# A change to a kernel

A Trainium2 kernel in Tile for eight cores. Each change is traced through the code before it is run; then its result is given, and at the end why.

## The inputs

From the reference program:

~~~python
kernel_name = 'mk_adj_resnorm_d1_adj_r2_9a4d7a'
_drawn_inputs = setup_float32
def setup_float32(seed: int=0):
    np.random.seed(seed)
    _w = jnp.asarray
    def _rec_inputs():
        import jax
        import jax.numpy as jnp
        _gk = jax.random.key(0)
        x = -0.0005207 + 1.001 * jax.random.normal(jax.random.fold_in(_gk, 1), (8, 1024, 64), jnp.float32)
        _a = jax.random.bernoulli(jax.random.fold_in(_gk, 2), 0.0078125, (1024, 1024))
        _a = jnp.logical_or(_a, jnp.swapaxes(_a, -1, -2))
        _a = jnp.logical_or(_a, jnp.eye(1024, dtype=bool))
        _af = _a.astype(jnp.float32)
        _af = _af * jax.random.uniform(jax.random.fold_in(_gk, 3), (1024, 1024), jnp.float32, 0.05, 1)
        adj = _af
        return (x, adj)
    x, adj = _rec_inputs()
    def _L0_gnn_setup():
        import jax, jax.numpy as jnp
        import numpy as np
        B, N, C_IN, C_OUT = (16, 1024, 64, 64)
        key = jax.random.key(0)
        ks = jax.random.split(key, 7)
        scale = 1.0 / np.sqrt(C_IN)
        return {'x': jax.random.normal(ks[0], (B, N, C_IN), dtype=jnp.float32), 'adj': jax.random.uniform(ks[1], (N, N), dtype=jnp.float32), 'Wq': jax.random.normal(ks[2], (C_OUT, C_IN), dtype=jnp.float32) * scale, 'bq': jax.random.normal(ks[3], (C_OUT,), dtype=jnp.float32) * scale, 'Wk': jax.random.normal(ks[4], (C_OUT, C_IN), dtype=jnp.float32) * scale, 'bk': jax.random.normal(ks[5], (C_OUT,), dtype=jnp.float32) * scale, 'Wv': jax.random.normal(ks[6], (C_OUT, C_IN), dtype=jnp.float32) * scale}
    _L0_gnn_all = _L0_gnn_setup()
    _L0_gnn_in = {k: v for k, v in _L0_gnn_all.items() if k in ('Wq', 'bq', 'Wk', 'bk', 'Wv')}
    del _L0_gnn_all
    return {'x': x, 'adj': adj, 'L0_gnn_Wq': _L0_gnn_in['Wq'], 'L0_gnn_bq': _L0_gnn_in['bq'], 'L0_gnn_Wk': _L0_gnn_in['Wk'], 'L0_gnn_bk': _L0_gnn_in['bk'], 'L0_gnn_Wv': _L0_gnn_in['Wv']}
def setup_float32(seed=0):
    import zlib
    import numpy as np
    out = dict(_drawn_inputs(seed))
    spreads = {}
    factors = {}
    for name, (base, spread) in spreads.items():
        noise = np.random.default_rng([zlib.crc32(name.encode()), seed]).standard_normal(out[name].shape)
        drawn = base * np.exp(spread * noise) if base else spread * noise
        out[name] = jnp.asarray(drawn.astype(out[name].dtype))
    for name, factor in factors.items():
        out[name] = (out[name] * factor).astype(out[name].dtype)
    return out
def setup_inputs():
    return {k: jnp.asarray(v).astype(jnp.bfloat16) for k, v in setup_float32(0).items()}
~~~

## The kernel

This version passes the check below.

~~~python
from contextlib import ExitStack
from concourse import bass, mybir
from concourse.replica_groups import get_dma_mask_from_physical, logical_to_physical_core_id
from concourse.libnrt import PhysicalAddress
BF = mybir.dt.bfloat16
F32 = mybir.dt.float32
ALU = mybir.AluOpType
ACT = mybir.ActivationFunctionType
AX = mybir.AxisListType
ENG = mybir.EngineType
def input_shard_spec():
    return {}
def route_to_rank0(arm):
    dst = logical_to_physical_core_id(arm.logical - arm.logical % 8)
    return PhysicalAddress.from_phys(dst), get_dma_mask_from_physical(arm.pa.phys, dst)
def batch_of(rank):
    return 2 * (rank % 4) + rank // 4
SLOTS = [slice(1, 4), slice(4, 7, 2), slice(5, 8, 2)]
def group_of(batch):
    return [batch in range(8)[slots] for slots in SLOTS].index(True)
def kernel(tc, ins, outs):
    nc = tc.nc
    LIMIT = 1e30
    ROOT = (float.fromhex("0x1.9ep-12"), (64e-5 ** 0.5) / 64 - float.fromhex("0x1.9ep-12"))
    VECTOR_SUMS = (0, 1, 4, 5)
    out = outs[0]
    x, adj = ins["x"], ins["adj"]
    wq_d, wk_d, wv_d, bk_d = (ins["L0_gnn_" + n] for n in ("Wq", "Wk", "Wv", "bk"))
    groups = [list(range(8))]
    with (
        tc.sbuf_pool(name="sb", bufs=1) as sb,
        tc.psum_pool(name="ps_m", bufs=2) as ps_m,
        tc.psum_pool(name="ps_b", bufs=1) as ps_b,
        ExitStack() as upper,
    ):
        ps_a = upper.enter_context(tc.psum_pool(name="ps_a", bufs=2))
        turn = [0]
        def wide(shape, dt, name):
            turn[0] += 1
            return (ps_b if turn[0] % 3 == 1 else ps_a).tile(shape, dt, tag="S", name=name)
        xb = sb.tile([128, 8, 64], BF, name="xb")
        adjr = sb.tile([128, 1024], BF, name="adjr")
        X = sb.tile([128, 8, 8, 64], BF, name="X")
        w = sb.tile([128, 3, 64], BF, name="w")
        bk = sb.tile([128, 1], BF, name="bk")
        nc.scalar.dma_start(out=w[0:64, 1], in_=wq_d[:, :])
        adj_v = adj.rearrange("(p r) k -> r p k", r=8)
        for arm in tc.SwitchCoreId([ENG.SP], n=128):
            rank = arm.logical % 8
            nc.sync.dma_start(out=xb[:], in_=x[batch_of(rank)].rearrange("(p t) c -> p t c", t=8))
            nc.sync.dma_start(out=w[0:64, 0], in_=wk_d[:, :])
            nc.sync.dma_start(out=bk[0:64], in_=bk_d[:].unsqueeze(1))
            nc.sync.dma_start(out=adjr[:], in_=adj_v[rank])
        xv = x.rearrange("b (p t) c -> p b t c", t=8)
        for r0, r1 in ((0, 4), (4, 6), (6, 8)):
            nc.sync.dma_start(out=X[:, r0:r1], in_=xv[:, batch_of(r0):batch_of(r1 - 1) + 1:2])
        ident = sb.tile([128, 128], BF, name="ident")
        nc.gpsimd.memset(ident[:], 0.0)
        nc.gpsimd.affine_select(out=ident[:], in_=ident[:], compare_op=ALU.not_equal, fill=1.0,
                                base=0, pattern=[[-1, 128]], channel_multiplier=1)
        cen = sb.tile([64, 64], BF, name="cen")
        nc.gpsimd.memset(cen[:], -1.0 / 64)
        nc.gpsimd.affine_select(out=cen[:], in_=cen[:], compare_op=ALU.not_equal, fill=63.0 / 64,
                                base=0, pattern=[[-1, 64]], channel_multiplier=1)
        cen2 = sb.tile([128, 128], BF, name="cen2")
        nc.gpsimd.memset(cen2[:], 0.0)
        nc.gpsimd.memset(cen2[0:64, 0:64], -1.0 / 64)
        nc.gpsimd.memset(cen2[64:128, 64:128], -1.0 / 64)
        nc.gpsimd.affine_select(out=cen2[:], in_=cen2[:], compare_op=ALU.not_equal, fill=63.0 / 64,
                                base=0, pattern=[[-1, 128]], channel_multiplier=1)
        sq = [sb.tile([128, 4, 65], F32, name=f"sq{h}") for h in range(2)]
        nc.gpsimd.dma_start(out=w[0:64, 2], in_=wv_d[:, :])
        wvc = sb.tile([128, 128], BF, name="wvc")
        nc.gpsimd.memset(wvc[:], 0.0)
        warm = sb.tile([128, 512], BF, name="warm")
        ones = sb.tile([128, 128], BF, name="ones")
        nc.gpsimd.memset(ones[:], 1.0)
        root = sb.tile([128, 2], BF, name="root")
        nc.gpsimd.memset(root[0:64], ROOT[0])
        nc.gpsimd.memset(root[64:128], ROOT[1])
        M = sb.tile([128, 128], BF, name="M")
        gb = sb.tile([128, 1], F32, name="gb")
        xT = sb.tile([128, 512], BF, name="xT")
        gT = sb.tile([128, 1024], BF, name="gT")
        aT = sb.tile([128, 8, 128], BF, name="aT")
        tsend = sb.tile([128, 8, 64], BF, name="tsend")
        tT = sb.tile([128, 2, 128], BF, name="tT")
        td = sb.tile([128, 4, 64], BF, name="td")
        flat = [sb.tile([128, 256], F32, name=f"flat{h}") for h in range(2)]
        trecv = sb.tile([128, 8, 64], BF, name="trecv")
        P = sb.tile([128, 8, 1024], BF, name="P")
        nmax = sb.tile([128, 8], F32, name="nmax")
        rsum = sb.tile([128, 8], F32, name="rsum")
        rinv = sb.tile([128, 8], F32, name="rinv")
        ts = sb.tile([128, 8, 64], BF, name="ts")
        copy = sb.tile([128, 1024], BF, name="copy")
        junk = sb.tile([128, 1024], BF, name="junk")
        S = {}
        def scores(r):
            if r not in S:
                S[r] = wide([128, 1024], F32, "S")
            at = 128 * (0, 1, 4, 5, 2, 3, 6, 7)[r]
            for h in range(2):
                rows = slice(64 * h, 64 * h + 64)
                nc.tensor.matmul(S[r][:, 512 * h:512 * h + 512], lhsT=gT[rows, at:at + 128], rhs=xT[rows, :],
                                 start=True, stop=True)
        def rowmax(r):
            nc.vector.tensor_reduce(nmax[:, r:r + 1], S[r][:, 0:128], axis=AX.X, op=ALU.max, negate=True)
        def exps(r):
            nc.scalar.activation(P[:, r], S[r][:], ACT.Exp, bias=nmax[:, r:r + 1],
                                 accum_out=None if r in VECTOR_SUMS else rsum[:, r:r + 1])
        def rowsum(r):
            nc.vector.tensor_scalar(out=junk[:], in0=P[:, r], scalar1=1.0, scalar2=0.0, op0=ALU.mult, op1=ALU.add,
                                    accum_out=rsum[:, r:r + 1])
        def scale(eng, r):
            eng.tensor_scalar(out=ts[:, r], in0=trecv[:, r], scalar1=rinv[:, r:r + 1], scalar2=None, op0=ALU.mult)
        def norm(eng, r0, r1):
            nc.vector.reciprocal(rinv[:, r0:r1], rsum[:, r0:r1])
            for r in range(r0, r1):
                scale(eng, r)
        def pv(r, last=3, lhs=ts, rhs=None):
            for h in range(2):
                nc.tensor.matmul(U[64 * h:64 * h + 64, :], lhsT=lhs[:, r], rhs=(P[:, r] if rhs is None else rhs)[:, 512 * h:512 * h + 512],
                                 start=r == 0, stop=r == last)
        with tc.manual_schedule(engines={ENG.PE, ENG.Activation, ENG.DVE}):
            nc.scalar.preload_act_table_set("natural_log_exp_and_others")
            nc.vector.memset(warm[:], 0.0)
            pz = ps_m.tile([128, 512], F32, tag="m", name="pz")
            def fill(dst, n, cols=512):
                for _ in range(n):
                    nc.tensor.matmul(dst[:, 0:cols], lhsT=warm[:, 0:128], rhs=warm[:, 0:cols], start=True, stop=True)
            fill(pz[:], 4)
            fill(pz[:], 1, 256)
            px = [wide([128, 2, 512], BF, f"px{i}") for i in range(2)]
            def transpose_x(i):
                for t in range(4):
                    half = slice(64 * (t // 2), 64 * (t // 2) + 64)
                    nc.tensor.transpose(px[i][half, 0, 128 * (t % 2):128 * (t % 2) + 128], xb[:, 4 * i + t], ident[:])
                nc.vector.tensor_copy(out=xT[:, 256 * i:256 * i + 256], in_=px[i][:, 0, 0:256])
            transpose_x(0)
            pm = wide([128, 2, 512], F32, "pm")
            for h in range(2):
                half = slice(64 * h, 64 * h + 64)
                nc.tensor.matmul(pm[half, 0, 0:64], lhsT=w[0:64, 0], rhs=w[0:64, 1], start=True, stop=True)
            nc.scalar.copy(M[:].rearrange("p (a b) -> p a b", a=2), pm[:, 0, 0:64].unsqueeze(1).broadcast_to([128, 2, 64]))
            transpose_x(1)
            for h in range(2):
                half = slice(64 * h, 64 * h + 64)
                nc.tensor.matmul(pm[half, 1, 0:1], lhsT=w[0:64, 1], rhs=bk[0:64], start=True, stop=True)
            nc.scalar.copy(gb[:], pm[:, 1, 0:1])
            pg0 = ps_m.tile([128, 512], F32, tag="m", name="pg0")
            nc.tensor.matmul(pg0[:, 0:128], lhsT=M[0:64, :], rhs=xT[0:64, 0:128], start=True, stop=True)
            nc.vector.tensor_scalar(out=gT[:, 0:128], in0=pg0[:, 0:128], scalar1=gb[:], scalar2=None, op0=ALU.add)
            pg = [wide([128, 512], F32, f"pg{i + 1}") for i in range(2)]
            nc.tensor.matmul(pg[0][:, 0:384], lhsT=M[0:64, :], rhs=xT[0:64, 128:512], start=True, stop=True)
            nc.tensor.matmul(pg[1][:], lhsT=M[64:128, :], rhs=xT[64:128, :], start=True, stop=True)
            nc.vector.tensor_scalar(out=gT[:, 128:512], in0=pg[0][:, 0:384], scalar1=gb[:], scalar2=None, op0=ALU.add)
            nc.scalar.activation(gT[:, 512:1024], pg[1][:], ACT.Identity, bias=gb[:])
            nc.tensor.matmul(pg0[:, 128:256], lhsT=gT[0:64, 0:128], rhs=xT[0:64, 0:128], start=True, stop=True)
            nc.vector.tensor_reduce(nmax[:, 0:1], pg0[:, 128:256], axis=AX.X, op=ALU.max, negate=True)
            scores(0)
            ad = adjr[:].rearrange("p (q t) -> p t q", t=8)
            pa = []
            def transpose_adj(i):
                pa.append(ps_m.tile([128, 4, 128], BF, tag="m", name=f"pa{i}"))
                for t in range(4):
                    nc.tensor.transpose(pa[i][:, t], ad[:, 4 * i + t], ident[:])
            exps(0)
            scores(1)
            rowmax(1)
            scores(2)
            exps(1)
            transpose_adj(0)
            rowmax(2)
            rowsum(0)
            nc.vector.tensor_copy(out=aT[:, 0:4], in_=pa[0][:])
            transpose_adj(1)
            nc.vector.tensor_copy(out=aT[:, 4:8], in_=pa[1][:])
            pt = [ps_m.tile([128, 512], F32, tag="m", name=f"pt{i}") for i in range(2)]
            part = [slice(0, 6), slice(6, 8)]
            def tmat(i):
                for t in range(8):
                    nc.tensor.matmul(pt[i][:, 0:64 * (part[i].stop - part[i].start)], lhsT=aT[:, t], rhs=X[:, part[i], t, :],
                                     start=t == 0, stop=t == 7)
            def evacuate_t(i):
                nc.vector.tensor_copy(out=tsend[:, part[i]].rearrange("p r f -> p (r f)"),
                                      in_=pt[i][:, 0:64 * (part[i].stop - part[i].start)])
            scores(3)
            rowmax(3)
            exps(2)
            scores(4)
            rowsum(1)
            rowmax(4)
            exps(3)
            tmat(0)
            nc.vector.reciprocal(rinv[:, 0:1], rsum[:, 0:1])
            nc.vector.tensor_scalar(out=copy[:], in0=P[:, 0], scalar1=rinv[:, 0:1], scalar2=None, op0=ALU.mult)
            evacuate_t(0)
            scores(5)
            rowmax(5)
            tmat(1)
            evacuate_t(1)
            with tc.collective(replica_groups=groups, shared_outs=[trecv[:]], sems=1) as cc:
                inc = cc.remote_dma_broadcast_einops(trecv[:], tsend[:], remote_sem=cc.sems[0],
                                                     rearrange="R P S F -> S P R F")
                cc.wait_inc(cc.sems[0], inc, acquire=[trecv[:]])
            pw = ps_m.tile([128, 512], F32, tag="m", name="pw")
            for h in range(2):
                half = slice(64 * h, 64 * h + 64)
                nc.tensor.matmul(pw[half, 0:64], lhsT=w[0:64, 2], rhs=cen[:], start=True, stop=True)
            tt = ps_m.tile([128, 1024], BF, tag="m", name="tt")
            U = ps_m.tile([128, 512], F32, tag="m", name="U")
            tp = ps_m.tile([128, 4, 64], F32, tag="m", name="tp")
            halves = [slice(0, 64), slice(64, 128)]
            def token(h, g):
                return po[h][g // 3][:, 65 * (g % 3):65 * (g % 3) + 65]
            def three(h):
                return po[h][0][:, 0:195].rearrange("p (g f) -> p g f", g=3)
            def places(h, c, rows=slice(0, 128)):
                if c == 0:
                    return [(three(h)[rows, 0:3:2], slice(0, 128))]
                return [(three(h)[rows, 1:2], slice(0, 64)), (po[h][1][rows, 0:65].unsqueeze(1), slice(64, 128))]
            def residual(h):
                for c in range(2):
                    at = 128 * (2 * h + c)
                    for half in halves:
                        for o, cols in places(h, c, half):
                            first = c == 0 or cols.start > 0
                            nc.tensor.matmul(o[:, :, 0:64], lhsT=xT[:, at + half.start:at + half.stop], rhs=cen2[:, cols],
                                             start=first, stop=False, skip_group_check=True)
                            nc.tensor.matmul(o[:, :, 64], lhsT=ones[:, half], rhs=root[:, 0:(cols.stop - cols.start) // 64], start=False, stop=False, skip_group_check=True)
            for half in halves:
                nc.vector.tensor_copy(out=wvc[half, half], in_=pw[half, 0:64])
            scores(6)
            rowmax(6)
            exps(4)
            nc.vector.reciprocal(rinv[:, 1:4], rsum[:, 1:4])
            exps(5)
            scores(7)
            rowmax(7)
            exps(6)
            rowsum(4)
            upper.close()
            ps_o = upper.enter_context(tc.psum_pool(name="ps_o", bufs=1, reuse_waits="tile"))
            po = [[ps_o.tile([128, 512], F32, tag=f"po{h}{k}", name=f"po{h}{k}") for k in range(2)] for h in range(2)]
            residual(0)
            for j in range(2):
                for i in range(2):
                    nc.tensor.transpose(tt[halves[i], 128 * j:128 * j + 128], trecv[:, 4 + 2 * j + i], ident[:])
            scale(nc.vector, 1)
            scale(nc.gpsimd, 2)
            scale(nc.gpsimd, 3)
            nc.vector.reciprocal(rinv[:, 4:5], rsum[:, 4:5])
            nc.vector.tensor_copy(out=tT[:].rearrange("p j m -> p (j m)"), in_=tt[:, 0:256])
            pv(0, lhs=trecv, rhs=copy)
            pv(1)
            for j in range(2):
                for half in halves:
                    nc.tensor.matmul(tp[half, 2 * j:2 * j + 2].rearrange("p r f -> p (r f)"), lhsT=tT[:, j, half], rhs=wvc[:], start=True, stop=True)
            pv(2)
            pv(3)
            residual(1)
            exps(7)
            def direct(r, h, banks=(0, 1)):
                for g in [g for k in banks for g in ((0, 2, 1), (3,))[k]]:
                    n = 512 * (g // 2) + 128 * (2 * h + g % 2)
                    nc.tensor.matmul(token(h, g)[:, 0:64], lhsT=P[:, r, n:n + 128], rhs=td[:, r - 4], start=False, stop=False, skip_group_check=True)
            def project(h, banks=(0, 1)):
                for c in range(2):
                    for o, cols in places(h, c):
                        if cols.start // 64 not in banks:
                            continue
                        nc.tensor.matmul(o[:, :, 0:64], lhsT=uT[h][:, 128 * c:128 * c + 128], rhs=wvc[:, cols],
                                         start=False, stop=False, skip_group_check=True)
            uT = [sb.tile([128, 256], BF, name=f"uT{h}") for h in range(2)]
            def scale_direct(r0, r1):
                nc.vector.tensor_tensor(out=td[:, r0 - 4:r1 - 4], in0=tp[:, r0 - 4:r1 - 4],
                                        in1=rinv[:, r0:r1].unsqueeze(2).broadcast_to([128, r1 - r0, 64]), op=ALU.mult)
            rowsum(5)
            scale_direct(4, 5)
            for r in (6, 5):
                nc.vector.reciprocal(rinv[:, r:r + 1], rsum[:, r:r + 1])
            for r in (6, 5):
                scale_direct(r, r + 1)
            for r in (4, 6, 5):
                direct(r, 0)
            for h in range(2):
                nc.scalar.copy(uT[h][:], U[:, 256 * h:256 * h + 256])
            project(0)
            fine = sb.tile([128, 8], BF, name="fine")
            count = sb.tile([1, 1], mybir.dt.int32, name="count")
            safe = ps_b.tile([128, 1024], F32, tag="S", name="safe")
            nc.vector.reciprocal(rinv[:, 7:8], rsum[:, 7:8])
            nc.vector.tensor_scalar(out=fine[:], in0=rsum[:], scalar1=LIMIT, scalar2=None, op0=ALU.is_le)
            nc.vector.tensor_scalar(out=td[:, 3], in0=tp[:, 3], scalar1=rinv[:, 7:8], scalar2=None, op0=ALU.mult)
            direct(7, 0)
            nc.tensor.matmul(safe[:, 0:8], lhsT=ones[:], rhs=fine[:], start=True, stop=True)
            for k in (1, 0):
                for r in range(4, 7):
                    direct(r, 1, (k,))
                project(1, (k,))
                direct(7, 1, (k,))
            every = sb.tile([128, 2, 8, 256], BF, name="every")
            yo = [sb.tile([128, 256], BF, name=f"yo{h}") for h in range(2)]
            z = [sb.tile([128, 65], F32, name=f"z{h}") for h in range(2)]
            var = [sb.tile([128, 4], F32, name=f"var{h}") for h in range(2)]
            lnv = [sb.tile([128, 4], F32, name=f"lnv{h}") for h in range(2)]
            rstd = [sb.tile([128, 4], F32, name=f"rstd{h}") for h in range(2)]
            ov = out.rearrange("b (p h t) c -> h p b (t c)", h=2, t=4)
            with tc.collective(replica_groups=groups, shared_outs=[every[:]], sems=6) as cc:
                def square_vector(h):
                    nc.vector.tensor_copy(out=z[h][:], in_=token(h, 3))
                    nc.vector.scalar_tensor_tensor(out=sq[h][:, 3], in0=z[h][:], scalar=1.0 / 64, in1=z[h][:], op0=ALU.mult, op1=ALU.mult,
                                                   accum_out=var[h][:, 3:4])
                def square_scalar(h, g, add=True):
                    nc.scalar.activation(sq[h][:, g], token(h, g), ACT.Square, scale=0.125, accum_out=var[h][:, g:g + 1] if add else None)
                def log(h):
                    nc.scalar.activation(lnv[h][:], var[h][:], ACT.Ln)
                def rsqrt(h):
                    nc.scalar.activation(rstd[h][:], lnv[h][:], ACT.Exp, scale=-0.5)
                def scaled(eng, h, n, src):
                    eng.tensor_tensor(out=yo[h][:, 0:64 * n].rearrange("p (g f) -> p g f", f=64), in0=src,
                                      in1=rstd[h][:, 0:n].unsqueeze(2).broadcast_to([128, n, 64]), op=ALU.mult)
                def output(h):
                    scaled(nc.vector, h, 3, three(h)[:, :, 0:64])
                    nc.scalar.activation(yo[h][:, 192:256], token(h, 3)[:, 0:64], ACT.Copy, scale=rstd[h][:, 3:4])
                for g in range(3):
                    square_scalar(0, g)
                square_vector(0)
                nc.vector.tensor_reduce(count[:], safe[0:1, 0:8], axis=AX.X, op=ALU.min)
                log(0)
                square_vector(1)
                square_scalar(1, 0, add=False)
                nc.vector.tensor_reduce(var[1][:, 0:1], sq[1][:, 0], axis=AX.X, op=ALU.add)
                rsqrt(0)
                square_scalar(1, 1)
                output(0)
                square_scalar(1, 2)
                log(1)
                rsqrt(1)
                output(1)
                ok = nc.values_load(count[:], engines=[ENG.PE, ENG.Activation, ENG.Pool, ENG.DVE])
                with tc.If(ok < 128):
                    for r in range(8):
                        S[r] = safe
                        scores(r)
                        nc.vector.tensor_reduce(nmax[:, r:r + 1], safe[:], axis=AX.X, op=ALU.max, negate=True)
                        exps(r)
                        if r in VECTOR_SUMS:
                            rowsum(r)
                        norm(nc.vector, r, r + 1)
                        pv(r, last=7)
                    for h in range(2):
                        nc.scalar.copy(uT[h][:], U[:, 256 * h:256 * h + 256])
                        residual(h)
                        project(h)
                        for g in range(4):
                            square_scalar(h, g)
                        log(h)
                        rsqrt(h)
                        nc.vector.tensor_copy(out=flat[h][:, 0:192].rearrange("p (g f) -> p g f", f=64), in_=three(h)[:, :, 0:64])
                        nc.vector.tensor_copy(out=flat[h][:, 192:256], in_=token(h, 3)[:, 0:64])
                        scaled(nc.gpsimd, h, 4, flat[h][:].rearrange("p (g f) -> p g f", f=64))
                for arm in tc.SwitchCoreId([ENG.Pool, ENG.SP], n=128):
                    rank = arm.logical % 8
                    if not rank:
                        cc.wait_entry_barrier(synchronizes=[every[:]])
                    if rank:
                        pa0, mask = route_to_rank0(arm)
                        b = batch_of(rank)
                        for h in range(2):
                            cc.remote_dma(every[:, h, b], yo[h][:], remote_sem=cc.sems[3 * h + group_of(b)],
                                          pid=pa0.pnc, routing_id=pa0.rid, dma_engine_mask=mask)
                    else:
                        for h in range(2):
                            nc.sync.dma_start(out=ov[h][:, 0], in_=yo[h][:])
                        for h in range(2):
                            for k, slots in enumerate(SLOTS):
                                n_inc = 0
                                for s in range(1, 8):
                                    if group_of(batch_of(s)) == k:
                                        a = logical_to_physical_core_id(arm.logical + s)
                                        n_inc += get_dma_mask_from_physical(a, arm.pa.phys).bit_count()
                                cc.wait_inc(cc.sems[3 * h + k], n_inc, acquire=[every[:, h, slots]])
                                nc.sync.dma_start(out=ov[h][:, slots], in_=every[:, h, slots])
~~~

## The check

Each version is built for the chip and then run in the instruction-level simulator with its race detector on. The run must end, and the outputs must be finite and agree with the reference within bounds. A version can fail by a data race, a semaphore race, a deadlock, NaN or inf, wrong values, a read of memory that it has not written, or a refusal by the build. The simulator fills memory that was never written with NaN and refuses most reads of bytes that still belong to an earlier tile. Tile gives a tile its slot at its first write; tiles of one tag take their slots in the order in which the code first writes them, while other ready work may be reordered; a deadlock over slots is found when the kernel is built. The race detector takes semaphore waits and drains, with what follows from them, as order. Queue order serves between TensorE's matmuls and transposes, except in the row-tile case below; on another engine it does not order a compute instruction's write after an earlier compute instruction's read, whatever the distance. It also counts as data races, when nothing orders them, two engines on one PSUM bank and 32-partition quadrant, reads included; two matmuls from different row tiles of one tiling mode into one bank and quadrant; and two Pool instructions in which different Q7 cores both read or both write the same 16 partitions, the cores being counted from each operand's start partition. A wait on an engine's compute instruction covers its earlier compute instructions. Most reads of SBUF or PSUM bytes last written under another tensor's name are refused, padding included.

## Change 1, to the kernel above

~~~diff
--- before.py
+++ after.py
@@ -75,6 +75,8 @@
         warm = sb.tile([128, 512], BF, name="warm")
         ones = sb.tile([128, 128], BF, name="ones")
         nc.gpsimd.memset(ones[:], 1.0)
+        unit = sb.tile([128, 1], F32, name="unit")
+        nc.gpsimd.memset(unit[:], 1.0)
         root = sb.tile([128, 2], BF, name="root")
         nc.gpsimd.memset(root[0:64], ROOT[0])
         nc.gpsimd.memset(root[64:128], ROOT[1])
@@ -278,8 +280,8 @@
                                         in1=rinv[:, r0:r1].unsqueeze(2).broadcast_to([128, r1 - r0, 64]), op=ALU.mult)
             rowsum(5)
             scale_direct(4, 5)
-            for r in (6, 5):
-                nc.vector.reciprocal(rinv[:, r:r + 1], rsum[:, r:r + 1])
+            nc.gpsimd.tensor_tensor(out=rinv[:, 6:7], in0=unit[:], in1=rsum[:, 6:7], op=ALU.divide)
+            nc.vector.reciprocal(rinv[:, 5:6], rsum[:, 5:6])
             for r in (6, 5):
                 scale_direct(r, r + 1)
             for r in (4, 6, 5):
~~~

### Trace

1. The hunks, in order.
   - Hunk 1 adds SBUF tile `unit`, [128, 1] F32, in the bufs=1 pool `sb` under its own name, and a Pool memset of it to 1.0 over all 128 partitions.
   - Hunk 2 removes the DVE reciprocal of `rsum` columns 6 and 5 as a loop. Column 6 becomes `nc.gpsimd.tensor_tensor(out=rinv[:, 6:7], in0=unit[:], in1=rsum[:, 6:7], op=ALU.divide)`. Column 5 stays a DVE reciprocal. No PSUM bank, matmul flag, pool tag in PSUM or explicit semaphore is altered.

2. Space and first write of `unit`. The tile needs 4 bytes per partition, a small padded slot, and no other tile shares its tag, so no slot is recycled. The memset writes partitions 0-127 under the name `unit`. The only reader is the divide. Both run on Pool and both start at partition 0, so core k writes and later reads partitions 16k..16k+15 itself. The Trainium skill warns that consecutive Pool instructions are no barrier when a different core wrote the data; here the core is the same, and Tile orders the tracked read after write on `unit`.

3. Who writes `rsum[:, 6:7]`? Row 6 is not in `VECTOR_SUMS = (0, 1, 4, 5)`, so `exps(6)` on ScalarE writes it through `accum_out=... rsum[:, r:r + 1]`. `exps(6)` is traced before the divide. The edge ACT to Pool is a tracked read after write on one tile, and Tile places the semaphore. `manual_schedule` lists PE, Activation and DVE; it fixes their order and does not take the dependence away. Column 7 is written by `exps(7)`, other bytes, so its overlap in time with the Pool read is harmless. Column 5 is DVE's `rowsum(5)`, disjoint as well.

4. Who reads `rinv[:, 6:7]`? `for r in (6, 5): scale_direct(r, r + 1)`. First trip: `rinv[:, 6:7]` broadcast to [128, 1, 64] and `tp[:, 2:3]`, on DVE. DVE formerly needed its own predecessor; now it needs Pool, a cross-engine edge that Tile covers. Second trip reads column 5, which DVE wrote. Before them `scale_direct(4, 5)` reads column 4, and later column 7 is written and read by DVE. Pool's earlier `scale(nc.gpsimd, 2)` and 3 read `rinv` columns 2 and 3 only.

5. Could the fallback overwrite under Pool? Inside `tc.If`, `exps(6)` rewrites `rsum[:, 6:7]` and `norm` rewrites `rinv[:, 6:7]`. The Pool divide finishes before `scale_direct(6, 7)` starts, and the DVE reduce into `count` is later on DVE. The branch value comes from `count`, so every engine entering it is behind that chain. No race follows.

6. Could the new edge close a cycle? Pool's divide waits for ACT `exps(6)`, which needs `scores(6)` and `rowmax(6)`, all traced before `residual(0)`. None waits for `scale_direct(6, 7)`. Pool is free to be reordered, so could its `values_load` come first on its queue? That load depends on DVE's `count`, which follows `scale_direct(6, 7)`, which depends on the divide; an ordering that respects edges keeps the divide ahead. The same holds for the entry barrier and sends, whose data `yo` lie later still. Pool work before it, `scale` 2 and 3, waits for `trecv` from the first collective, which needs every core's `tsend`, whose writes are traced before `scores(6)`. No cycle.

7. Legality. All three operands are SBUF F32 [128, 1], start at partition 0 and at a multiple of 4 bytes. GpSimd may not touch PSUM, and none is touched. The passing code already builds a `nc.gpsimd.tensor_tensor`, with `op=ALU.mult`. Is `divide` accepted for Pool? The Trainium skill does not say which two-input operations the Pool kernel takes, so this remains the open point. The output is fp32, so no low-precision check is involved.

8. Values. 1.0 / `rsum` equals the reciprocal up to fp32 rounding, then `td` is rounded to BF. A row sum of infinity gives 0 either way, and `fine` with `LIMIT` still tests `rsum`. `direct(6, ·)` therefore uses the same weights within rounding.

9. Weighing. Ordering, slots, names and values close. The riskiest new access is the DVE read of `rinv[:, 6:7]` across engines, closed by Tile's dependence on the line in `scale_direct`. The remaining doubt is a build refusal of `divide` on Pool, which no printed line supports. The forecast is a pass.

Verdict before the run: it passes the check (chance of passing: 77 in 100).

### Result

The version was refused by the build.

~~~text
AssertionError: tensor_tensor on nc.gpsimd: divide with in0 dt.float32, in1 dt.float32 and out dt.float32 has no Pool-engine datapath: with a floating-point out the Pool engine runs only pow, or add, subtract and mult on floating-point inputs (neuron-cc: NCC_IBIR766 "the Pool engine only supports pow/add/subtract/mult for float TensorTensor", or NCC_IXCG966 / NCC_IXCG083 when in0 is a 32- or 64-bit integer); use nc.vector.tensor_tensor
~~~

## Trying a fix

The message refuses a `tensor_tensor` on `nc.gpsimd` with op divide and in0, in1 and out all dt.float32: with a floating-point output the Pool engine runs only pow, or add, subtract and mult. The only such line is the one that change 1 adds, `nc.gpsimd.tensor_tensor(out=rinv[:, 6:7], in0=unit[:], in1=rsum[:, 6:7], op=ALU.divide)`. Step 7 left this question open; the refusal answers it. The other Pool `tensor_tensor`, in `scaled`, uses `ALU.mult`, which is on the list. A repair has to supply the reciprocal of column 6 on Pool by a listed operation. Pow does: `rsum` raised to -1 is 1 / `rsum`. So the base becomes in0 and the constant tile becomes in1, holding -1.0. Moving the line to DVE as the message proposes would undo the change.

~~~diff
--- before.py
+++ after.py
@@ -77,5 +77,5 @@
         nc.gpsimd.memset(ones[:], 1.0)
         unit = sb.tile([128, 1], F32, name="unit")
-        nc.gpsimd.memset(unit[:], 1.0)
+        nc.gpsimd.memset(unit[:], -1.0)
         root = sb.tile([128, 2], BF, name="root")
         nc.gpsimd.memset(root[0:64], ROOT[0])
@@ -281,5 +281,5 @@
             rowsum(5)
             scale_direct(4, 5)
-            nc.gpsimd.tensor_tensor(out=rinv[:, 6:7], in0=unit[:], in1=rsum[:, 6:7], op=ALU.divide)
+            nc.gpsimd.tensor_tensor(out=rinv[:, 6:7], in0=rsum[:, 6:7], in1=unit[:], op=ALU.pow)
             nc.vector.reciprocal(rinv[:, 5:6], rsum[:, 5:6])
             for r in (6, 5):
~~~

The message itself lists pow for this engine and these dtypes, so the build should accept the line. The tiles, shapes and dependences stay as traced: Pool waits for `exps(6)`, and DVE waits for Pool before it scales `td`. A positive row sum to the power -1 is its reciprocal within rounding, and infinity gives 0. The remaining risks are a further condition on pow, or a race that the refusal hid; both look small. Chance of passing: 87 in 100.

The patched version passed the check.

The run confirms that the build accepts `ALU.pow` on Pool with F32 tiles and that the check passes; the patched version was not run on a chip. The patch cures the fault for the check. It keeps column 6 on Pool with the same waits as change 1, and gives up only the division itself, for a power. The run does not show how closely the power matches the DVE reciprocal, beyond the outputs staying within bounds.

## Why change 1 failed

The rule that decides comes from the build's message: with a floating-point output, Pool's `tensor_tensor` has a fixed short list of operations, and divide is not on it. The assertion fires before any simulation. Before the change these lines were protected because columns 5 and 6 both went through `nc.vector.reciprocal(rinv[:, r:r + 1], rsum[:, r:r + 1])`, an instruction of the Vector engine, to which that list does not apply.

On a chip. The build refuses this version, so no program exists and nothing reaches a chip.

The trace in hindsight. Step 7 asked the deciding question, "Is `divide` accepted for Pool?", and left it open. Step 9 then turned the open point into a pass: a refusal is one "which no printed line supports". Legality was thereby assumed. The passing kernel's Pool arithmetic on tensors, in `scale` and `scaled`, is all `ALU.mult`, and every reciprocal is on `nc.vector`. The divide was thus the one new pair of engine and operation with nothing behind it, and deserved most of the doubt. The code could not prove the refusal; the builder's rule does.

Steps 2, 3, 4 and 6 describe tiles and dependences that the patched version keeps, and its pass agrees with them. Step 8's claim about a divide was not tested, since no version with the Pool divide was built; the pass shows only that the power's values stay within bounds. The result does not say whether the `tc.If` branch of step 5 was taken.

To carry over. When a change moves an elementwise operation to the Pool engine, check that the engine supports that exact ALU operation for those dtypes: as the message puts it, for a `tensor_tensor` with a floating-point output the Pool engine runs only pow, or add, subtract and mult on floating-point inputs, so a divide is refused, while a reciprocal can be written as a power of -1.
